# A change to a kernel

A Trainium2 kernel in raw Bass. Each change is traced through the code before it is run; then its result is given, and at the end why.

## The inputs

From the reference program:

~~~python
kernel_name = 'mk_gnn_resnorm_d4_gnn_r8_7e25ef'
~~~

The reference program's inputs, by name, type and shape:

~~~text
x: float32 [6250, 64]
src: int32 [206250]
dst: int32 [206250]
edge_attr_32: float32 [206250, 32]
edge_weight: float32 [206250]
edge_weight_n2: float32 [206250]
L0_gnn_W_low: float32 [64, 64]
L0_gnn_W_high: float32 [64, 64]
L0_gnn_W_mlp: float32 [64, 64]
L0_gnn_av_low: float32 [64, 1]
L0_gnn_av_high: float32 [64, 1]
L0_gnn_av_mlp: float32 [64, 1]
L0_gnn_att_vec: float32 [3, 3]
L1_gnn_u: float32 [16, 1]
L1_gnn_W1: float32 [97, 128]
L1_gnn_b1: float32 [128]
L1_gnn_W2: float32 [128, 64]
L1_gnn_b2: float32 [64]
L2_gnn_g: float32 [64, 256]
L2_gnn_mu: float32 [4, 2]
L2_gnn_sigma: float32 [4, 2]
L2_gnn_root: float32 [64, 64]
L2_gnn_bias: float32 [64]
L3_gnn_W1: float32 [64, 160]
L3_gnn_b1: float32 [64]
L3_gnn_W2: float32 [64, 64]
L3_gnn_b2: float32 [64]
L3_gnn_w_ih: float32 [192, 64]
L3_gnn_w_hh: float32 [192, 64]
L3_gnn_b_ih: float32 [192]
L3_gnn_b_hh: float32 [192]
~~~

## The kernel

This version passes the check below. Parts that the changes do not touch are left out, as marked.

~~~python
import concourse.bass as bass
from concourse import mybir
from contextlib import ExitStack
P = 128
CB = 32
BE = P * CB
SC = 9
SR = P * SC
NR = 4
SUB = 7
D = 64
F = 32
RW = F + 4
AT_DST, AT_LOW, AT_HIGH, AT_SRC = F, F + 1, F + 2, F + 3
HID = 128
W = 128
WS = 160
MW = 40
TB = 7
BIG = 3.0e38
EPS = 1e-5
# ... lines 22 to 26 left out
AX = mybir.AxisListType.X
# ... lines 28 to 32 left out
    tiles = -(-(n + 1) // P)
    tiles = -(-tiles // TB) * TB
    z = Names()
    z.n, z.e, z.NBK, z.EP = n, e, blocks, blocks * BE
    z.NT, z.NP, z.NB = tiles, tiles * P, tiles // TB
# ... lines 38 to 41 left out
    z.pairs = max(1, -(-(z.EP - 3 * 2048) // 4096))
# ... lines 43 to 46 left out
def at(g, size=1):
    return bass.ds(g * size, size)
def wait(eng, sem, value):
    if isinstance(value, int) and value <= 0:
        return
    eng.wait_ge(sem, value)
# ... lines 53 to 58 left out
def over_blocks(eng, blocks, body):
    if blocks > 1:
        with eng.Fori(0, blocks - 1) as b:
            body(b, True)
    body(blocks - 1, False)
def make(nc, ctx):
    def sb(name, shape, dt=fp32):
        return ctx.enter_context(nc.sbuf_tensor(name, shape, dt))
    def ps(name, shape, dt=fp32):
        return ctx.enter_context(nc.psum_tensor(name, shape, dt))
    def sem(name):
        return nc.alloc_semaphore(name)
    return sb, ps, sem
# ... lines 72 to 74 left out
        sb, ps, sem = make(nc, ctx)
# ... lines 76 to 98 left out
        ones_set = sem("ones_set")
# ... lines 100 to 114 left out
            def _(act):
                act.dma_start(src_g[:, :], a["src_rows"].rearrange("(g e) -> g e", g=NBK)).then_inc(rows_loaded, 16)
                act.dma_start(dst_i[:, :], a["dst_pc"]).then_inc(dst_loaded, 16)
                act.wait_ge(lo_ready, 1)
                act.dma_start(a["lo_d"], lo_b[:, :]).then_inc(lo_out, 16)
                act.wait_ge(lo_out, 16)
# ... lines 121 to 186 left out
    NT, NBK, HC = z.NT, z.NBK, CB // 2
    BK = 8
    with ExitStack() as ctx:
        sb, ps, sem = make(nc, ctx)
# ... lines 191 to 222 left out
        deg = ps("deg", [P, 512])[0:1, :]
# ... lines 224 to 525 left out
def grouping(nc, z, k, a):
    G = NR * z.NBK
    with ExitStack() as ctx:
        sb, ps, sem = make(nc, ctx)
# ... lines 530 to 535 left out
        first = ps("group_first", [P, 512])[:, 0:G]
# ... lines 537 to 540 left out
            def _(sp):
                for e, r in enumerate((0, SR - 1)):
                    sp.dma_start(ends[:, e, :, :], rows[:, :, r, AT_DST:AT_DST + 2]).then_inc(ends_in, 16)
            @block.tensor
            def _(pe):
                pe.wait_ge(ends_ready, 1)
                nc.tensor.matmul(first, k.ones[0:1, :], ends_f[:, 0, :], start=True, stop=True).then_inc(first_ready, 1)
# ... lines 548 to 604 left out
        sb, ps, sem = make(nc, ctx)
        row = [sb(f"r0_row{j}", [P, SC, RW]) for j in range(3)]
        xs = [sb(f"r0_x{j}", [P, SC, D]) for j in range(3)]
# ... lines 608 to 614 left out
        deg = sb("r0_deg", [1, z.NC])
        cols = [sb(f"r0_cols{j}", [1, MW], i32) for j in range(3)]
# ... lines 617 to 622 left out
        deg_turned, through = sem("r0_deg_turned"), sem("r0_through")
# ... lines 624 to 629 left out
        deg_in, free, val_ready, ones_set, deg_done, deg_out = (
            sem(n) for n in ("r0_deg_in", "r0_free", "r0_val_ready", "r0_ones_set", "r0_deg_done", "r0_deg_out"))
# ... lines 632 to 665 left out
            def _(act):
                count = n_windows(act, k)
                def body(n, m, b, j, r):
                    before = windows_before(act, z, k, m)
                    with act.Fori(0, count) as w:
                        act.wait_ge(onehot_ready[j], before + m + w + 1)
                        nc.scalar.activation(hot16[j][:, :], onehot[j][:, :, :].rearrange("p c w -> p (c w)"),
                                             ACT.Copy).then_inc(hot16_ready[j], 1)
                over_rounds(act, z, k, body)
# ... lines 675 to 746 left out
    mean = s[:, 0:TB]
    var = s[:, TB:2 * TB]
# ... lines 749 to 765 left out
def norm_scalar(nc, act, s, b, eps_in, eps_out):
    act.wait_ge(eps_in, b + 1)
    nc.scalar.activation(s[:, 2 * TB:3 * TB], s[:, TB:2 * TB], ACT.Sqrt).then_inc(eps_out, 1)
def layer0_nodes(nc, z, k, a):
    with ExitStack() as ctx:
        sb, ps, sem = make(nc, ctx)
# ... lines 772 to 777 left out
        xt = sb("xt", [D, TB * P])
        agg = sb("agg", [P, TB * P])
# ... lines 780 to 788 left out
        consts_in, x_in, staged, mm, relu, feats, sig, logit, expd, eps_in, eps_out, done = (
            sem(n) for n in ("consts_in", "x0_in", "staged", "branches_ready", "relu_ready", "feats_ready",
                             "sigmoid_ready", "logits_ready", "exp_ready", "var_ready", "std_ready", "x1_ready"))
        xt_in = sem("xt_in")
# ... lines 793 to 820 left out
                def stage(b):
                    sc.activation(agg[:, :], k.acc0[:, at(b, TB * P)], ACT.Copy).then_inc(staged, 1)
# ... lines 823 to 894 left out
        sb, ps, sem = make(nc, ctx)
# ... lines 896 to 905 left out
    NT = z.NT
    with ExitStack() as ctx:
        sb, ps, sem = make(nc, ctx)
        incl = sb("incl_t", [P, NT + 1])
        pairs = sb("pairs_f", [P, 1])
# ... lines 911 to 919 left out
            def _(pe):
                nc.tensor.matmul(below[:, :], k.after[:, :], k.cnt_sec[:, :], start=True, stop=True).then_inc(sums, 1)
                nc.tensor.matmul(total[:, :], k.ones[:, :], k.cnt_sec[:, :], start=True, stop=True).then_inc(sums, 1)
            @block.gpsimd
            def _(pool):
                pool.iota(steps_i[:, :], pattern=[[4096, z.pairs]], base=3 * 2048, channel_multiplier=0).then_inc(iotas, 1)
                pool.iota(trash_i[:, :], pattern=[[P, 3 * SC]], base=z.SR4, channel_multiplier=1).then_inc(iotas, 1)
# ... lines 927 to 958 left out
    NT = z.NT
    with ExitStack() as ctx:
        sb, ps, sem = make(nc, ctx)
# ... lines 962 to 966 left out
        lo = sb("s_lo", [P, SC])
        hi = sb("s_hi", [P, SC])
# ... lines 969 to 980 left out
        turned = ps("s_turned", [P, 2, 1024], bf16)
# ... lines 982 to 1044 left out
                def spread(n, j):
                    act.wait_ge(keys_ready, n + 1)
                    sc.activation(keys[:, :, :], key[j][:, :].unsqueeze(2).to_broadcast([P, SC, P]), ACT.Copy).then_inc(bc_in, 1)
                def copies(n):
                    act.wait_ge(turned_ready, n + 1)
                    sc.activation(lo_hot[:, 0:8 * P], turned[:, 0, :], ACT.Copy).then_inc(lo_hot_ready, 1)
                    sc.activation(lo_hot[:, 8 * P:SC * P], turned[:, 1, 0:(SC - 8) * P], ACT.Copy).then_inc(lo_hot_ready, 1)
# ... lines 1052 to 1061 left out
                def spread(n):
                    pe.wait_ge(bc_in, n + 1)
                    for c in range(SC):
                        last = mm(key_bc[:, c // 4, (c % 4) * P:(c % 4 + 1) * P], keys[:, c, :], k.ident[:, :], start=True, stop=True)
                    last.then_inc(bc_ready, 1)
# ... lines 1067 to 1151 left out
    S = TU * P
    with ExitStack() as ctx:
        sb, ps, sem = make(nc, ctx)
# ... lines 1155 to 1168 left out
        laid, key_laid, turned, keys_ready, same_ready, cut_ready, scanned, back_ready, st_ready, starts = (
            sem(n) for n in ("laid_out", "key_laid_out", "turned", "keys_ready", "same_ready", "cut_ready", "scanned", "back_ready", "st_ready", "store_starts"))
        with nc.Block() as block:
            @block.sync
            def _(sp):
                pairs = scan_pairs(sp, z, k)
                def step(j, b):
                    wait(sp, laid, j - 1)
                    wait(sp, key_laid, j - 1)
                    sp.sem_inc(starts, 1)
                    for q in range(4):
                        sp.dma_start(ld[b][:, q, :], quarter(a["sorted_d"], z, pairs, q, j)).then_inc(ld_in[b], 16)
                over_pairs(sp, pairs, step)
# ... lines 1182 to 1277 left out
def layer1_nodes(nc, z, k, a):
    Z = 3 * F + 2
    NB = z.NB
    with ExitStack() as ctx:
        sb, ps, sem = make(nc, ctx)
        ends = sb("ends", [P, z.NT, 2 * F])
        w1 = sb("l1_w1", [Z, HID])
        w2 = sb("l1_w2", [HID, D])
        b2 = sb("l1_b2", [P, D])
# ... lines 1287 to 1305 left out
        mean = part[:, 1, 0:TB]
        ends_in = [sem(f"ends_in{b}") for b in range(NB)]
        consts_in, edge_in, zb_ready, zt_ready, zt_copied, ht_ready, ht_copied, o_ready, o_read, eps_in, eps_out = (
            sem(n) for n in ("l1_consts", "edge_in", "zb_ready", "zt_ready", "zt_copied", "ht_ready", "ht_copied",
                             "o_ready", "o_read", "l1_var_ready", "l1_std_ready"))
        halves = ((0, 4), (4, TB))
        with nc.Block() as block:
# ... lines 1313 to 1324 left out
            def _(pool):
                for t in range(z.NT):
                    pool.indirect_dma_start(ends[:, t, :], None, a["scan_d"][:, :],
                                            bass.IndirectOffsetOnAxis(ap=k.end_i[:, t:t + 1], axis=0)).then_inc(ends_in[t // TB], 16)
            @block.vector
            def _(dve):
# ... lines 1331 to 1373 left out
                def features(b):
                    out, tiles = zb[b % 2], slice(b * TB, (b + 1) * TB)
# ... lines 1376 to 1389 left out
                def finish(b):
                    x = block_of(k, b)
                    var, std = s[:, 0:TB], s[:, TB:2 * TB]
# ... lines 1393 to 1417 left out
            def _(pe):
                def turn(b):
                    pe.wait_ge(zb_ready, b + 1)
                    for t in range(TB):
                        last = nc.tensor.transpose(zt_ps[:, t // 4, (t % 4) * P:(t % 4 + 1) * P], zb[b % 2][:, t, :], k.ident[:, :])
                    last.then_inc(zt_ready, 1)
# ... lines 1424 to 1439 left out
            def _(act):
# ... lines 1441 to 1445 left out
                def root(b):
                    act.wait_ge(eps_in, b + 1)
                    sc.activation(s[:, TB:2 * TB], s[:, 0:TB], ACT.Sqrt).then_inc(eps_out, 1)
# ... lines 1449 to 1456 left out
def block_of(k, b):
    return k.x[:, at(b, TB * D)].rearrange("p (t d) -> p t d", d=D)
def layer2(nc, z, k, a):
    with ExitStack() as ctx:
        sb, ps, sem = make(nc, ctx)
# ... lines 1462 to 1470 left out
def layer2_tables(nc, z, k, a):
    with ExitStack() as ctx:
        sb, ps, sem = make(nc, ctx)
# ... lines 1474 to 1476 left out
        root = sb("root_deg", [P, z.NT])
# ... lines 1478 to 1482 left out
        consts_in, deg_ready, root_ready, diff_ready, gain_ready, scaled_ready, starts = (
            sem(n) for n in ("l2_consts", "late_deg_ready", "root_ready", "diff_ready", "gain_ready", "scaled_ready", "l2_starts"))
        xg_ready, xg_out, part_ready, left_ready = (sem(n) for n in ("xg_ready", "xg_out", "part_ready", "left_ready"))
        with nc.Block() as block:
            @block.sync
            def _(sp):
                sp.dma_start(mu[:, :, :], a["L2_gnn_mu"].unsqueeze(0).to_broadcast([P, 4, 2])).then_inc(consts_in, 16)
                sp.dma_start(sigma[:, :, :], a["L2_gnn_sigma"].unsqueeze(0).to_broadcast([P, 4, 2])).then_inc(consts_in, 16)
                sp.wait_ge(xg_ready, 2)
                sp.dma_start(a["xg_d"].rearrange("(t p) w -> p t w", p=P), xg[:, :, :]).then_inc(xg_out, 16)
                sp.wait_ge(xg_out, 16)
            @block.gpsimd
            def _(pool):
                pool.tensor_copy(xg[:, :, 0:D], k.x[:, :].rearrange("p (t d) -> p t d", d=D)).then_inc(xg_ready, 1)
# ... lines 1497 to 1514 left out
            def _(dve):
# ... lines 1516 to 1543 left out
                def scale(b):
                    for kk in range(4):
                        v.tensor_tensor(scaled[b % 2][:, :, kk, :], block_of(k, b),
                                        gain[:, 0, b * TB:(b + 1) * TB, kk:kk + 1].to_broadcast([P, TB, D]),
                                        ALU.mult).then_inc(scaled_ready, 1)
                def rest(b, s, source):
# ... lines 1550 to 1560 left out
def layer2_edges(nc, z, k, a):
    NBK, NT = z.NBK, z.NT
    NS = NT // SUB
    with ExitStack() as ctx:
        sb, ps, sem = make(nc, ctx)
        row = [sb(f"g_row{j}", [P, SC, RW]) for j in range(3)]
        xs = [sb(f"g_x{j}", [P, SC, D + 4]) for j in range(3)]
# ... lines 1568 to 1573 left out
        cols = sb("g_cols", [1, MW], i32)
# ... lines 1575 to 1581 left out
        turned, copied = sem("g_drel_turned"), sem("g_drel_copied")
# ... lines 1583 to 1586 left out
        with nc.Block() as block:
# ... lines 1588 to 1662 left out
            def _(dve):
# ... lines 1664 to 1692 left out
                def body(n, m, b, j, r):
# ... lines 1694 to 1701 left out
                    with dve.Fori(0, count) as w:
                        col = dve.value_load(cols[0:1, bass.ds(w, 1)], min_val=0, max_val=z.NP)
# ... lines 1704 to 1712 left out
def layer2_nodes(nc, z, k, a):
    with ExitStack() as ctx:
        sb, ps, sem = make(nc, ctx)
# ... lines 1716 to 1718 left out
        agg = sb("l2_agg", [P, 2, TB * P])
        xs = sb("l2_xs", [P, TB * D])
        xt = sb("l2_xt", [D, TB * P])
# ... lines 1722 to 1724 left out
        xt_ps = ps("l2_xt_ps", [D, 2, 512])
        pb = ps("l2_pb", [P, 5, 512])
        consts_in, staged, turned, xt_ready, mm, products_read, eps_in, eps_out, done = (
            sem(n) for n in ("l2n_consts", "l2_staged", "l2_turned", "l2_xt_ready", "l2_products", "l2_products_read", "l2_var_ready",
                             "l2_std_ready", "x3_ready"))
        halves = ((0, 4), (4, TB))
        with nc.Block() as block:
            @block.sync
            def _(sp):
                gv = a["L2_gnn_g"].rearrange("i (h two d) -> two i h d", h=2, two=2)
                for two in range(2):
                    sp.dma_start(g_w[two * D:(two + 1) * D, :, :], gv[two]).then_inc(consts_in, 16)
                sp.dma_start(root_w[:, :], a["L2_gnn_root"]).then_inc(consts_in, 16)
                sp.dma_start(bias[:, :], a["L2_gnn_bias"].rearrange("(a h) -> a h", a=1).to_broadcast([P, D])).then_inc(consts_in, 16)
            @block.scalar
            def _(act):
                sc = nc.scalar
                def stage(b):
                    sc.activation(xs[:, :], k.x[:, at(b, TB * D)], ACT.Copy).then_inc(staged, 1)
                    sc.activation(agg[:, 0, :], k.acc0[:, at(b, TB * P)], ACT.Copy).then_inc(staged, 1)
                    sc.activation(agg[:, 1, :], k.acc1[:, at(b, TB * P)], ACT.Copy).then_inc(staged, 1)
                def block_(b, more):
                    act.wait_ge(turned, b + 1)
                    for h, (t0, t1_) in enumerate(halves):
                        sc.activation(xt[:, t0 * P:t1_ * P], xt_ps[:, h, 0:(t1_ - t0) * P], ACT.Copy).then_inc(xt_ready, 1)
                    if more:
                        stage(b + 1)
                    norm_scalar(nc, act, s, b, eps_in, eps_out)
                stage(0)
                over_blocks(act, z.NB, block_)
            @block.tensor
            def _(pe):
                pe.wait_ge(consts_in, 16 * 4)
                pe.sem_inc(products_read, 1)
                with pe.Fori(0, z.NB) as b:
                    pe.wait_ge(staged, b * 3 + 3)
                    pe.wait_ge(products_read, b + 1)
                    for i in range(TB):
                        col = slice(i * P, (i + 1) * P)
# ... lines 1764 to 1770 left out
                    last.then_inc(turned, 1)
                    pe.wait_ge(xt_ready, b * 2 + 2)
# ... lines 1773 to 1777 left out
            def _(dve):
                v = nc.vector
                dve.wait_ge(consts_in, 16 * 4)
                with dve.Fori(0, z.NB) as b:
# ... lines 1782 to 1794 left out
                    dve.drain()
                    v.tensor_tensor(y[:, :, :], y[:, :, :], bias[:, :].unsqueeze(1).to_broadcast([P, TB, D]), ALU.add)
                    dve.drain()
                    v.scalar_tensor_tensor(out=y[:, :, :], in0=y[:, :, :], scalar=0.0, in1=block_of(k, b), op0=ALU.max, op1=ALU.add)
# ... lines 1799 to 1827 stand in the diff
        halves = ((0, 4), (4, TB))
        with nc.Block() as block:
            @block.sync
            def _(sp):
# ... lines 1832 to 1843 stand in the diff
                    sp.wait_ge(parts_ready, b + 1)
# ... lines 1845 to 1859 stand in the diff
                    dve.wait_ge(pq_ready, 2 * (b + 1))
                    v.tensor_copy(part[:, :, 0, :], q)
                    dve.drain()
                    v.tensor_tensor(left[:, :, :], q, part[:, :, 0, :], ALU.subtract)
# ... lines 1864 to 1866 left out
                    v.tensor_tensor(left[:, :, :], left[:, :, :], part[:, :, 1, :], ALU.subtract)
                    dve.drain()
                    v.tensor_copy(part[:, :, 2, :], left[:, :, :]).then_inc(parts_ready, 1)
# ... lines 1870 to 1902 stand in the diff
    NS = NT // SUB
    SA = 4
    SB = SUB - SA
    LAG = 3
    RING = LAG + 1
    with ExitStack() as ctx:
        sb, ps, sem = make(nc, ctx)
# ... lines 1910 to 1921 left out
        parts = [sb(f"m_parts{u}", [P, SUB, 4 * D], bf16) for u in range(RING)]
# ... lines 1923 to 1929 left out
        cols = sb("m_cols", [1, MW], i32)
# ... lines 1931 to 1949 left out
        with nc.Block() as block:
            @block.sync
            def _(sp):
                sp.wait_ge(consts_set, 1)
                for c in range(SA):
                    sp.dma_start(w_four[c * F:(c + 1) * F, c * D:(c + 1) * D], a["L3_gnn_W1"][2 * D:2 * D + F, :]).then_inc(consts_in, 16)
# ... lines 1956 to 1998 left out
            def _(pe):
                mm, turn = nc.tensor.matmul, nc.tensor.transpose
# ... lines 2001 to 2006 left out
                def turn_in(n, j, u):
                    pe.wait_ge(copied, n * (2 * NS) + (2 * u + 3))
                    first, second = u * SUB * F, (u * SUB + SA) * F
# ... lines 2010 to 2086 left out
            def _(act):
                sc = nc.scalar
                def copies(n, u):
                    act.wait_ge(turned, n * NS + (u + 1))
                    act.wait_ge(pre_ready, n * NS + (u + NS))
                    sc.activation(ea_t[u % 2][:, 0:P], ea_ps[u % 2][:, 0:P], ACT.Copy).then_inc(copied, 1)
                    sc.activation(ea_t[u % 2][0:SB * F, P:2 * P], ea_ps[u % 2][0:SB * F, P:2 * P], ACT.Copy).then_inc(copied, 1)
# ... lines 2094 to 2106 left out
                def body(n, m, b, j, r):
                    copies(n, 0)
                    for u in range(NS):
# ... lines 2110 to 2117 left out
                        if u == 3:
                            act.wait_ge(turned_s, n + 1)
                            sc.activation(ea_s[:, 0:2 * P], pre_s[:, 0, 0:2 * P], ACT.Copy).then_inc(copied_s, 1)
                            sc.activation(ea_s[0:(SC - 8) * F, 2 * P:3 * P], pre_s[0:(SC - 8) * F, 0, 2 * P:3 * P], ACT.Copy).then_inc(copied_s, 1)
# ... lines 2122 to 2130 left out
            def _(dve):
# ... lines 2132 to 2148 left out
                def take_high(n, u):
                    dve.wait_ge(hi_ready, n * NS + (u + 1))
                    v.scalar_tensor_tensor(left[u % RING][:, :].rearrange("p (s d) -> p s d", d=D),
                                           hid[u % 3][:, :].rearrange("p (s d) -> p s d", d=D), 0.0,
                                           parts[u % RING][:, :, 0:D], ALU.max, ALU.subtract).then_inc(left_ready, 1)
                def take_middle(n, u):
                    dve.wait_ge(mid_ready, n * NS + (u + 1))
                    v.tensor_tensor(parts[u % RING][:, :, 2 * D:3 * D], left[u % RING][:, :].rearrange("p (s d) -> p s d", d=D),
                                    parts[u % RING][:, :, D:2 * D], ALU.subtract).then_inc(lo_ready, 1)
# ... lines 2158 to 2183 left out
                def body(n, m, b, j, r):
# ... lines 2185 to 2187 left out
                    for u in range(NS):
# ... lines 2189 to 2206 left out
                        if u == 4:
                            dve.drain()
                            dve.wait_ge(pre_s_ready, n + 2)
                            for h, part in ((0, slice(0, 8 * D)), (1, slice(8 * D, SC * D))):
# ... lines 2211 to 2216 left out
                    with dve.Fori(0, count) as w:
                        col = dve.value_load(cols[0:1, bass.ds(w, 1)], min_val=0, max_val=z.NP)
                        v.tensor_scalar(rel[:, :], rel[:, :], -float(WS), None, ALU.add)
                        dve.wait_ge(win_ready, before + w + 1)
                        v.tensor_tensor(k.acc0[0:D, bass.ds(col, WS)], win_s[:, :], k.acc0[0:D, bass.ds(col, WS)], ALU.add)
                        dve.drain()
                        expand()
                    dve.wait_ge(hid_used, n * NS + (2 * NS + 1))
                    v.tensor_tensor(k.acc0[:, bass.ds(base, W)], win[:, :], k.acc0[:, bass.ds(base, W)], ALU.add).then_inc(fast_ready, 1)
# ... lines 2226 to 2367 stand in the diff
        sb, ps, sem = make(nc, ctx)
        k = Names()
        k.x = sb("x_nodes", [P, z.NT * D])
        k.sq = sb("squares", [P, TB, D])
        k.acc0 = sb("acc0", [P, z.NC])
        k.ones = sb("ones", [P, P])
        k.ident = sb("ident", [P, P])
        k.before = sb("before", [P, P])
        k.after = sb("after", [P, P])
# ... lines 2377 to 2395 left out
        dram = lambda name, shape, dt=fp32: nc.dram_tensor(name, shape, dt).ap()
        a["span_d"] = dram("span_d", (z.NBK, 2))
        a["lo_d"] = dram("lo_d", (z.NBK, BE), bf16)
        a["pay_d"] = dram("pay_d", (z.grid_rows + z.sec_rows, RW))
        a["drel_d"] = dram("drel_d", (NR * z.NBK + 1, P, z.NT))
        a["drow_d"] = dram("drow_d", (NR * z.NBK, z.NT, P), bf16)
        a["deg_w_d"] = dram("deg_w_d", (z.NC,))
# ... lines 2403 to 2408 stand in the diff
        a["parts_d"] = dram("parts_d", (z.NC, 3 * D), bf16)
        with nc.cleanup_on_exit():
            with ExitStack() as early:
                sb, ps, sem = make(nc, early)
                k.total = sb("total", [P, z.NT * F])
                k.most = sb("most", [P, z.NT * F])
                with ExitStack() as edges:
                    sb, ps, sem = make(nc, edges)
                    k.lo, k.hi, k.cell, k.near = (sb(m, [P, z.NBK * CB]) for m in ("lo", "hi", "cell", "near"))
                    setup(nc, z, k, a)
                    placing(nc, z, k, a)
                grouping(nc, z, k, a)
                layer0_rest(nc, z, k, a)
# ... lines 2422 to 2430 stand in the diff
    import concourse.bacc as bacc
    from concourse import mybir as mb
    from concourse.bass_utils import run_bass_kernel_spmd as run
    n, e = inputs['x'].shape[0], inputs['src'].shape[0]
    z = sizes(n, e)
    def rows(array, count, fill):
        array = np.ascontiguousarray(array)
        padded = np.full((count,) + array.shape[1:], fill, array.dtype)
        padded[:array.shape[0]] = array
        return padded
    def packed(count, ea, dst, low, high, src):
        bits = np.zeros((count, RW), np.int32)
        bits[:, 0:F] = ea.view(np.int32)
        bits[:, AT_DST] = dst
# ... lines 2445 to 2451 left out
    src, dst = np.ascontiguousarray(inputs['src']), np.ascontiguousarray(inputs['dst'])
# ... lines 2453 to 2482 left out
~~~

## The check

Each version is built for the chip and then run in the instruction-level simulator with its race detector on. The run must end, and the outputs must be finite and agree with the reference within bounds. A version can fail by a data race, a semaphore race, a deadlock, NaN or inf, wrong values, a read of memory that it has not written, or a refusal by the build. The simulator fills memory that was never written with NaN and refuses most reads of bytes that still belong to an earlier tile. The race detector takes semaphore waits and drains, with what follows from them, as order. Queue order serves between TensorE's matmuls and transposes, except in the row-tile case below; on another engine it does not order a compute instruction's write after an earlier compute instruction's read, whatever the distance. It also counts as data races, when nothing orders them, two engines on one PSUM bank and 32-partition quadrant, reads included; two matmuls from different row tiles of one tiling mode into one bank and quadrant; and two Pool instructions in which different Q7 cores both read or both write the same 16 partitions, the cores being counted from each operand's start partition. A wait on an engine's compute instruction covers its earlier compute instructions. Most reads of SBUF or PSUM bytes last written under another tensor's name are refused, padding included.

## Change 1, to the kernel above

~~~diff
--- before.py
+++ after.py
@@ -1799,29 +1799,36 @@
                     dve.drain()
                     v.tensor_tensor(y[:, :, :], y[:, :, :], block_of(k, b), ALU.add)
                     norm_vector(nc, dve, k, y, s, b, eps_in, eps_out, done)
-def layer3(nc, z, k, a):
+def layer3(nc, z, k, a, out):
     with ExitStack() as ctx:
         sb, ps, sem = make(nc, ctx)
         k.pq = sb("pq", [P, z.NT, 2 * D])
+        k.wx = sb("l3_wx", [D + 3, 4 * D])
+        k.wc = sb("l3_wc", [P, 3 * D])
         layer3_tables(nc, z, k, a)
         layer3_edges(nc, z, k, a)
-        layer3_nodes(nc, z, k, a)
+        layer3_nodes(nc, z, k, a, out)
 def layer3_tables(nc, z, k, a):
     with ExitStack() as ctx:
         sb, ps, sem = make(nc, ctx)
         w = sb("l3_w_nodes", [D + 1, 2 * D])
-        xs = sb("l3_xs", [P, TB * D])
-        xt = sb("l3_xt", [D + 1, TB * P])
+        w2 = sb("l3_w2", [D, 2 * D])
+        w_ih = sb("l3_w_ih", [D, 3 * D])
+        b2 = sb("l3_b2", [D, D + 3])
+        xt = [sb(f"l3_xt{b}", [D + 2, TB * P]) for b in range(2)]
         zero = sb("l3_zero", [P, 3 * D], bf16)
         parts = [sb(f"parts{b}", [P, TB, 3, D], bf16) for b in range(2)]
         left = sb("left", [P, TB, D])
-        parts_ready = sem("parts_ready")
-        xt_ps = ps("l3_xt_ps", [D, 2, 512])
-        pq_ps = ps("pq_ps", [P, 2, 512])
-        consts_in, staged, turned, xt_ready, products, pq_ready, one_set, zero_out, pq_out = (
-            sem(n) for n in ("l3_consts", "l3_staged", "l3_turned", "l3_xt_ready", "l3_products", "pq_ready", "one_set",
-                             "zero_out", "pq_out"))
+        xt_ps = [ps(f"l3_xt_ps{b}", [D, 2, 512]) for b in range(2)]
+        pq_ps = [ps(f"pq_ps{b}", [P, 2, 512]) for b in range(2)]
+        w_ps = [pq_ps[1][:, 0, 0:3 * D], pq_ps[1][0:D + 3, 1, 0:3 * D]]
+        (consts_in, w_in, turned, xt_ready, products, pq_ready, rows_set, zero_set, zero_out, deg_out, pq_out, parts_ready,
+         w_mixed, wc_kept, wx_kept) = (
+            sem(n) for n in ("l3_consts", "l3_w_in", "l3_turned", "l3_xt_ready", "l3_products", "pq_ready", "l3_rows_set",
+                             "l3_zero_set", "zero_out", "l3_deg_out", "pq_out", "parts_ready", "l3_w_mixed", "l3_wc_kept",
+                             "l3_wx_kept"))
         parts_out = [sem(f"parts_out{b}") for b in range(2)]
+        xt_out = [sem(f"l3_xt_out{b}") for b in range(2)]
         pv = a["from_src_d"].rearrange("(b t p) d -> b p t d", p=P, t=TB)
         qv = a["from_dst_d"][0:z.NP, :].rearrange("(b t p) d -> b p t d", p=P, t=TB)
         rv = a["parts_d"][0:z.NP, :].rearrange("(b t p) d -> b p t d", p=P, t=TB)
@@ -1832,12 +1839,15 @@
                 sp.dma_start(w[0:D, 0:D], a["L3_gnn_W1"][0:D, :]).then_inc(consts_in, 16)
                 sp.dma_start(w[0:D, D:2 * D], a["L3_gnn_W1"][D:2 * D, :]).then_inc(consts_in, 16)
                 sp.dma_start(w[D:D + 1, 0:D], a["L3_gnn_b1"].rearrange("(a h) -> a h", a=1)).then_inc(consts_in, 16)
-                sp.wait_ge(one_set, 2)
+                sp.wait_ge(zero_set, 1)
                 sp.dma_start(a["parts_d"][z.NP:z.NP + P, :], zero[:, :]).then_inc(zero_out, 16)
                 sp.dma_start(a["parts_d"][z.NP + P:z.NC, :], zero[0:z.NC - z.NP - P, :]).then_inc(zero_out, 16)
                 sp.dma_start(a["from_dst_d"][z.NP:z.NP + P, :], zero[:, 0:2 * D].bitcast(fp32)).then_inc(zero_out, 16)
                 sp.dma_start(a["from_dst_d"][z.NP + P:z.NC, :], zero[0:z.NC - z.NP - P, 0:2 * D].bitcast(fp32)).then_inc(zero_out, 16)
+                sp.wait_ge(rows_set, 5)
                 for b in range(z.NB):
+                    sp.wait_ge(xt_ready, 2 * b + 2)
+                    sp.dma_start(a["xt_d"][0:D + 2, b * TB * P:(b + 1) * TB * P], xt[b % 2][:, :]).then_inc(xt_out[b % 2], 16)
                     sp.wait_ge(pq_ready, 2 * (b + 1))
                     sp.dma_start(pv[b], k.pq[:, b * TB:(b + 1) * TB, 0:D]).then_inc(pq_out, 16)
                     sp.dma_start(qv[b], k.pq[:, b * TB:(b + 1) * TB, D:2 * D]).then_inc(pq_out, 16)
@@ -1845,15 +1855,36 @@
                     sp.dma_start(rv[b], parts[b % 2][:, :, :, :].rearrange("p t s d -> p t (s d)")).then_inc(parts_out[b % 2], 16)
                 for b in range(2):
                     wait(sp, parts_out[b], (z.NB + 1 - b) // 2 * 16)
+                    wait(sp, xt_out[b], (z.NB + 1 - b) // 2 * 16)
                 sp.wait_ge(pq_out, 32 * z.NB)
                 sp.wait_ge(zero_out, 64)
+            @block.gpsimd
+            def _(pool):
+                pool.wait_ge(rows_set, 3)
+                pool.dma_start(a["xt_d"][D + 2:D + 3, :], a["deg_d"].rearrange("(a n) -> a n", a=1)).then_inc(deg_out, 16)
+                pool.dma_start(w2[:, 0:D], a["L3_gnn_W2"]).then_inc(w_in, 16)
+                pool.dma_start(w2[:, D:2 * D], a["L3_gnn_W2"]).then_inc(w_in, 16)
+                pool.dma_start(w_ih[:, :], a["L3_gnn_w_ih"]).then_inc(w_in, 16)
+                pool.dma_start(b2[:, D + 2:D + 3], a["L3_gnn_b2"].rearrange("(h a) -> h a", a=1)).then_inc(w_in, 16)
+                pool.dma_start(k.wx[0:D, 0:2 * D], a["L3_gnn_w_hh"][:, 0:2 * D]).then_inc(w_in, 16)
+                pool.dma_start(k.wx[0:D, 3 * D:4 * D], a["L3_gnn_w_hh"][:, 2 * D:3 * D]).then_inc(w_in, 16)
+                b_hh = a["L3_gnn_b_hh"].rearrange("(a h) -> a h", a=1)
+                pool.dma_start(k.wx[D:D + 1, 0:2 * D], b_hh[:, 0:2 * D]).then_inc(w_in, 16)
+                pool.dma_start(k.wx[D:D + 1, 3 * D:4 * D], b_hh[:, 2 * D:3 * D]).then_inc(w_in, 16)
+                pool.dma_start(k.wx[D + 1:D + 2, 0:3 * D], a["L3_gnn_b_ih"].rearrange("(a h) -> a h", a=1)).then_inc(w_in, 16)
+                pool.wait_ge(deg_out, 16)
             @block.vector
             def _(dve):
                 v = nc.vector
-                v.memset(zero[:, :], 0.0).then_inc(one_set, 1)
-                v.memset(xt[D:D + 1, :], 1.0).then_inc(one_set, 1)
-                v.memset(w[D:D + 1, D:2 * D], 0.0).then_inc(one_set, 1)
-                v.memset(k.acc0[:, :], 0.0).then_inc(one_set, 1)
+                v.memset(zero[:, :], 0.0).then_inc(zero_set, 1)
+                v.memset(w[D:D + 1, D:2 * D], 0.0).then_inc(rows_set, 1)
+                v.memset(b2[:, 0:D + 2], 0.0).then_inc(rows_set, 1)
+                v.memset(k.wx[:, :], 0.0).then_inc(rows_set, 1)
+                v.memset(xt[0][D:D + 2, :], 1.0).then_inc(rows_set, 1)
+                v.memset(xt[1][D:D + 2, :], 1.0).then_inc(rows_set, 1)
+                v.memset(k.acc0[:, :], 0.0)
+                dve.wait_ge(w_mixed, 2)
+                v.tensor_tensor(k.wx[:, 0:3 * D], k.wx[:, 0:3 * D], w_ps[1], ALU.add).then_inc(wx_kept, 1)
                 for b in range(z.NB):
                     part, q = parts[b % 2], k.pq[:, b * TB:(b + 1) * TB, D:2 * D]
                     wait(dve, parts_out[b % 2], b // 2 * 16)
@@ -1870,33 +1901,49 @@
             @block.scalar
             def _(act):
                 sc = nc.scalar
+                def copies(b):
+                    act.wait_ge(turned, b + 1)
+                    wait(act, xt_out[b % 2], b // 2 * 16)
+                    wait(act, products, b - 1)
+                    for h, (t0, t1_) in enumerate(halves):
+                        sc.activation(xt[b % 2][0:D, t0 * P:t1_ * P], xt_ps[b % 2][:, h, 0:(t1_ - t0) * P],
+                                      ACT.Copy).then_inc(xt_ready, 1)
+                copies(0)
+                act.wait_ge(w_mixed, 2)
+                sc.activation(k.wc[:, :], w_ps[0], ACT.Copy).then_inc(wc_kept, 1)
                 for b in range(z.NB):
-                    wait(act, turned, b)
-                    sc.activation(xs[:, :], k.x[:, b * TB * D:(b + 1) * TB * D], ACT.Copy).then_inc(staged, 1)
-                    act.wait_ge(turned, b + 1)
-                    wait(act, products, b)
-                    for h, (t0, t1_) in enumerate(halves):
-                        sc.activation(xt[0:D, t0 * P:t1_ * P], xt_ps[:, h, 0:(t1_ - t0) * P], ACT.Copy).then_inc(xt_ready, 1)
+                    if b + 1 < z.NB:
+                        copies(b + 1)
                     act.wait_ge(products, b + 1)
                     for h, (t0, t1_) in enumerate(halves):
                         sc.activation(k.pq[:, b * TB + t0:b * TB + t1_, :],
-                                      pq_ps[:, h, 0:(t1_ - t0) * P].rearrange("p (t d) -> p t d", d=P), ACT.Copy).then_inc(pq_ready, 1)
+                                      pq_ps[b % 2][:, h, 0:(t1_ - t0) * P].rearrange("p (t d) -> p t d", d=P), ACT.Copy).then_inc(pq_ready, 1)
             @block.tensor
             def _(pe):
-                pe.wait_ge(consts_in, 16 * 3)
-                pe.wait_ge(one_set, 3)
-                for b in range(z.NB):
-                    pe.wait_ge(staged, b + 1)
-                    wait(pe, xt_ready, 2 * b)
+                def turn(b):
+                    wait(pe, xt_ready, 2 * (b - 1))
                     for i in range(TB):
-                        last = nc.tensor.transpose(xt_ps[:, i // 4, (i % 4) * P:(i % 4 + 1) * P], xs[:, i * D:(i + 1) * D],
+                        t = b * TB + i
+                        last = nc.tensor.transpose(xt_ps[b % 2][:, i // 4, (i % 4) * P:(i % 4 + 1) * P], k.x[:, t * D:(t + 1) * D],
                                                    k.ident[:, :])
                     last.then_inc(turned, 1)
+                turn(0)
+                pe.wait_ge(w_in, 16 * 9)
+                pe.wait_ge(rows_set, 5)
+                nc.tensor.matmul(w_ps[0], w2[:, :], w_ih[:, :], start=True, stop=True).then_inc(w_mixed, 1)
+                nc.tensor.matmul(w_ps[1], b2[:, :], w_ih[:, :], start=True, stop=True).then_inc(w_mixed, 1)
+                pe.wait_ge(consts_in, 16 * 3)
+                for b in range(z.NB):
+                    if b + 1 < z.NB:
+                        turn(b + 1)
                     pe.wait_ge(xt_ready, 2 * b + 2)
-                    wait(pe, pq_ready, 2 * b)
+                    if b == 1:
+                        pe.wait_ge(wc_kept, 1)
+                        pe.wait_ge(wx_kept, 1)
+                    wait(pe, pq_ready, 2 * (b - 1))
                     for i in range(TB):
-                        last = nc.tensor.matmul(pq_ps[:, i // 4, (i % 4) * P:(i % 4 + 1) * P], xt[:, i * P:(i + 1) * P], w[:, :],
-                                                start=True, stop=True)
+                        last = nc.tensor.matmul(pq_ps[b % 2][:, i // 4, (i % 4) * P:(i % 4 + 1) * P],
+                                                xt[b % 2][0:D + 1, i * P:(i + 1) * P], w[:, :], start=True, stop=True)
                     last.then_inc(products, 1)
 def layer3_edges(nc, z, k, a):
     NBK, NT = z.NBK, z.NT
@@ -2226,142 +2273,133 @@
                     dve.sem_inc(free, 1)
                 over_rounds(dve, z, k, body)
                 dve.drain()
-def layer3_nodes(nc, z, k, a):
-    GT = 4 * D
+def layer3_nodes(nc, z, k, a, out):
+    full, rest = z.n // P, z.n % P
+    early = z.NB - 2
     with ExitStack() as ctx:
         sb, ps, sem = make(nc, ctx)
-        w2 = sb("l3_w2", [P, D])
-        b2 = sb("l3_b2", [1, D])
-        deg = sb("l3_deg", [1, z.NP])
-        dg = sb("l3_dg", [1, TB * P])
-        w_ih = sb("l3_w_ih", [D + 1, 3 * D])
-        w_hh = sb("l3_w_hh", [D + 1, 3 * D])
-        xs = sb("n_xs", [P, TB * D])
-        xt = sb("n_xt", [D + 1, TB * P])
-        hs = sb("n_hs", [P, TB * P])
-        agg = sb("n_agg", [D + 1, TB * P])
-        rz = sb("n_rz", [P, TB, 2 * D])
-        nn = sb("n_n", [P, TB, D])
+        xt = sb("n_xt", [D + 3, z.NP])
+        rz = [sb(f"n_rz{b}", [P, TB, 2 * D]) for b in range(2)]
+        nn = [sb(f"n_n{b}", [P, TB, D]) for b in range(2)]
+        sq = [sb(f"n_sq{b}", [P, TB, D]) for b in range(2)]
         y = sb("y3", [P, TB, D])
-        s = sb("s3", [P, 3 * TB])
-        xt_ps = ps("n_xt_ps", [D, 2, 512])
-        agg_ps = ps("n_agg_ps", [D, 2, 512])
-        gates = ps("gates", [P, 4, 512])
-        (consts_in, ones_set, staged, turned, copied, summed, gates_ready, rz_ready, n_ready, n_done, eps_in, eps_out, done) = (
-            sem(n) for n in ("n_consts", "n_ones", "n_staged", "n_turned", "n_copied", "n_summed", "gates_ready", "rz_ready",
-                             "n_ready", "n_done", "n_var_ready", "n_std_ready", "x4_ready"))
+        mean = sb("n_mean", [P, TB])
+        var = sb("n_var", [P, z.NT])
+        std = sb("n_std", [P, z.NT])
+        gates = [ps(f"gates{h}", [P, 4, 4 * D]) for h in range(2)]
+        xt_in = [sem(f"n_xt_in{b}") for b in range(z.NB)]
+        gates_ready, rz_ready, n_ready, n_done, y_ready, sq_ready, var_ready, std_ready, done, out_done = (
+            sem(n) for n in ("gates_ready", "rz_ready", "n_ready", "n_done", "n_y_ready", "n_sq_ready", "n_var_ready",
+                             "n_std_ready", "x4_ready", "out_done"))
         halves = ((0, 4), (4, TB))
+        parts = ((0, early * TB), (early * TB, z.NT))
+        def nodes_of(b):
+            return k.x[:, b * TB * D:(b + 1) * TB * D].rearrange("p (t d) -> p t d", d=D)
         with nc.Block() as block:
             @block.sync
             def _(sp):
-                sp.dma_start(w2[0:D, :], a["L3_gnn_W2"]).then_inc(consts_in, 16)
-                sp.dma_start(w2[D:2 * D, :], a["L3_gnn_W2"]).then_inc(consts_in, 16)
-                sp.dma_start(deg[:, :], a["deg_d"].rearrange("(a n) -> a n", a=1)).then_inc(consts_in, 16)
-                sp.dma_start(w_ih[0:D, :], a["L3_gnn_w_ih"]).then_inc(consts_in, 16)
-                sp.dma_start(w_hh[0:D, :], a["L3_gnn_w_hh"]).then_inc(consts_in, 16)
-                sp.dma_start(b2[:, :], a["L3_gnn_b2"].rearrange("(a h) -> a h", a=1)).then_inc(consts_in, 16)
-                sp.dma_start(w_ih[D:D + 1, :], a["L3_gnn_b_ih"].rearrange("(a h) -> a h", a=1)).then_inc(consts_in, 16)
-                sp.dma_start(w_hh[D:D + 1, :], a["L3_gnn_b_hh"].rearrange("(a h) -> a h", a=1)).then_inc(consts_in, 16)
-            def gate(i, lo, hi):
-                o = (i % 2) * GT
-                return gates[:, i // 2, o + lo:o + hi]
-            def pairs(lo, hi):
-                six = gates[:, 0:3, :].rearrange("p a (b n) -> p a b n", b=2)[:, :, :, lo:hi]
-                return ((six, slice(0, 6)), (gates[:, 3, lo:hi], slice(6, 7)))
+                for b in range(z.NB):
+                    cols = slice(b * TB * P, (b + 1) * TB * P)
+                    sp.dma_start(xt[:, cols], a["xt_d"][:, cols]).then_inc(xt_in[b], 16)
+                begun = 0
+                for b in range(z.NB):
+                    sp.wait_ge(done, b + 1)
+                    t0, t1_ = b * TB, min((b + 1) * TB, full)
+                    if t1_ > t0:
+                        sp.dma_start(out[t0 * P:t1_ * P, :].rearrange("(t p) d -> p t d", p=P),
+                                     k.x[:, t0 * D:t1_ * D].rearrange("p (t d) -> p t d", d=D)).then_inc(out_done, 16)
+                        begun += 1
+                    if rest and t0 <= full < t0 + TB:
+                        sp.dma_start(out[full * P:z.n, :], k.x[0:rest, full * D:(full + 1) * D]).then_inc(out_done, 16)
+                        begun += 1
+                sp.wait_ge(out_done, 16 * begun)
+            @block.tensor
+            def _(pe):
+                for b in range(z.NB):
+                    pe.wait_ge(xt_in[b], 16)
+                    for h, (t0, t1_) in enumerate(halves):
+                        wait(pe, n_ready, 2 * (b - 1) + h + 1)
+                        for i in range(t0, t1_):
+                            col = slice((b * TB + i) * P, (b * TB + i + 1) * P)
+                            nc.tensor.matmul(gates[h][:, i - t0, :], xt[:, col], k.wx[:, :], start=True, stop=False)
+                            last = nc.tensor.matmul(gates[h][:, i - t0, 0:3 * D], k.acc0[:, col], k.wc[:, :], start=False, stop=True)
+                        last.then_inc(gates_ready, 1)
             @block.scalar
             def _(act):
                 sc = nc.scalar
-                def stage(b):
-                    sc.activation(xs[:, :], k.x[:, at(b, TB * D)], ACT.Copy).then_inc(staged, 1)
-                    sc.activation(hs[:, :], k.acc0[:, at(b, TB * P)], ACT.Copy).then_inc(staged, 1)
-                    sc.activation(dg[:, :], deg[:, at(b, TB * P)], ACT.Copy).then_inc(staged, 1)
-                def copies(b):
-                    act.wait_ge(turned, b + 1)
+                def square(b):
+                    act.wait_ge(y_ready, b + 1)
+                    sc.activation(sq[b % 2][:, :, :], nodes_of(b), ACT.Square).then_inc(sq_ready, 1)
+                def root(i):
+                    lo, hi = parts[i]
+                    act.wait_ge(var_ready, i + 1)
+                    sc.activation(std[:, lo:hi], var[:, lo:hi], ACT.Sqrt).then_inc(std_ready, 1)
+                for b in range(z.NB):
+                    wait(act, y_ready, b - 1)
                     for h, (t0, t1_) in enumerate(halves):
-                        sc.activation(xt[0:D, t0 * P:t1_ * P], xt_ps[:, h, 0:(t1_ - t0) * P], ACT.Copy).then_inc(copied, 1)
-                        sc.activation(agg[0:D, t0 * P:t1_ * P], agg_ps[:, h, 0:(t1_ - t0) * P], ACT.Copy).then_inc(copied, 1)
-                def block_(b, more):
-                    if more:
-                        stage(b + 1)
-                    act.wait_ge(gates_ready, b + 1)
-                    for src, tiles in pairs(0, 2 * D):
-                        if tiles.start:
-                            dst = rz[:, 6, :]
-                        else:
-                            dst = rz[:, 0:6, :].rearrange("p (a b) n -> p a b n", b=2)
-                        sc.activation(dst, src, ACT.Sigmoid).then_inc(rz_ready, 1)
-                    act.wait_ge(n_ready, b + 2)
-                    sc.activation(nn[:, :, :], nn[:, :, :], ACT.Tanh).then_inc(n_done, 1)
-                    if more:
-                        copies(b + 1)
-                    norm_scalar(nc, act, s, b, eps_in, eps_out)
-                act.wait_ge(consts_in, 16 * 8)
-                stage(0)
-                copies(0)
-                over_blocks(act, z.NB, block_)
-            @block.tensor
-            def _(pe):
-                pe.wait_ge(consts_in, 16 * 8)
-                pe.wait_ge(ones_set, 2)
-                pe.sem_inc(n_ready, 1)
-                with pe.Fori(0, z.NB) as b:
-                    pe.wait_ge(staged, b * 3 + 3)
-                    pe.sem_inc(summed, 1)
-                    for h, (t0, t1_) in enumerate(halves):
-                        nc.tensor.matmul(agg_ps[:, h, 0:(t1_ - t0) * P], w2[:, :], hs[:, t0 * P:t1_ * P], start=True, stop=False)
-                        nc.tensor.matmul(agg_ps[:, h, 0:(t1_ - t0) * P], b2[:, :], dg[:, t0 * P:t1_ * P], start=False, stop=True)
-                    for i in range(TB):
-                        last = nc.tensor.transpose(xt_ps[:, i // 4, (i % 4) * P:(i % 4 + 1) * P], xs[:, i * D:(i + 1) * D],
-                                                   k.ident[:, :])
-                    last.then_inc(turned, 1)
-                    pe.wait_ge(copied, b * 4 + 4)
-                    pe.wait_ge(n_ready, b + 1)
-                    for i in range(TB):
-                        col = slice(i * P, (i + 1) * P)
-                        nc.tensor.matmul(gate(i, 0, 2 * D), agg[:, col], w_ih[:, 0:2 * D], start=True, stop=False)
-                        nc.tensor.matmul(gate(i, 0, 2 * D), xt[:, col], w_hh[:, 0:2 * D], start=False, stop=True)
-                        nc.tensor.matmul(gate(i, 2 * D, 3 * D), agg[:, col], w_ih[:, 2 * D:3 * D], start=True, stop=True)
-                        last = nc.tensor.matmul(gate(i, 3 * D, 4 * D), xt[:, col], w_hh[:, 2 * D:3 * D], start=True, stop=True)
-                    last.then_inc(gates_ready, 1)
-                pe.wait_ge(summed, z.NB)
+                        act.wait_ge(gates_ready, 2 * b + h + 1)
+                        sc.activation(rz[b % 2][:, t0:t1_, :], gates[h][:, 0:t1_ - t0, 0:2 * D], ACT.Sigmoid).then_inc(rz_ready, 1)
+                    act.wait_ge(n_ready, 2 * b + 2)
+                    sc.activation(nn[b % 2][:, :, :], nn[b % 2][:, :, :], ACT.Tanh).then_inc(n_done, 1)
+                    if b:
+                        square(b - 1)
+                root(0)
+                square(z.NB - 1)
+                root(1)
             @block.vector
             def _(dve):
                 v = nc.vector
-                v.memset(xt[D:D + 1, :], 1.0).then_inc(ones_set, 1)
-                v.memset(agg[D:D + 1, :], 1.0).then_inc(ones_set, 1)
-                def tiles_of(x, tiles):
-                    return x[:, 6, :] if tiles.start else x[:, 0:6, :].rearrange("p (a b) n -> p a b n", b=2)
-                with dve.Fori(0, z.NB) as b:
-                    dve.drain()
-                    dve.wait_ge(rz_ready, b * 2 + 2)
-                    for src, tiles in pairs(3 * D, 4 * D):
-                        v.tensor_tensor(tiles_of(nn, tiles), src, tiles_of(rz[:, :, 0:D], tiles), ALU.mult)
-                    dve.drain()
-                    for (src, tiles), inc in zip(pairs(2 * D, 3 * D), (0, 1)):
-                        last = v.tensor_tensor(tiles_of(nn, tiles), src, tiles_of(nn, tiles), ALU.add)
-                    dve.drain().then_inc(n_ready, 1)
+                def candidates(b):
+                    for h, (t0, t1_) in enumerate(halves):
+                        dve.wait_ge(rz_ready, 2 * b + h + 1)
+                        n = nn[b % 2][:, t0:t1_, :]
+                        v.tensor_tensor(n, gates[h][:, 0:t1_ - t0, 3 * D:4 * D], rz[b % 2][:, t0:t1_, 0:D], ALU.mult)
+                        dve.drain()
+                        v.tensor_tensor(n, gates[h][:, 0:t1_ - t0, 2 * D:3 * D], n, ALU.add).then_inc(n_ready, 1)
+                def mix(b):
+                    x, n = nodes_of(b), nn[b % 2][:, :, :]
                     dve.wait_ge(n_done, b + 1)
-                    v.tensor_tensor(y[:, :, :], block_of(k, b), nn[:, :, :], ALU.subtract)
-                    dve.drain()
-                    v.tensor_tensor(y[:, :, :], y[:, :, :], rz[:, :, D:2 * D], ALU.mult)
-                    dve.drain()
-                    v.tensor_tensor(y[:, :, :], y[:, :, :], nn[:, :, :], ALU.add)
-                    dve.drain()
-                    v.tensor_tensor(y[:, :, :], y[:, :, :], block_of(k, b), ALU.add)
-                    norm_vector(nc, dve, k, y, s, b, eps_in, eps_out, done)
-def write_out(nc, z, k, out):
-    with ExitStack() as ctx:
-        sb, ps, sem = make(nc, ctx)
-        out_done = sem("out_done")
-        full, rest = z.n // P, z.n % P
-        with nc.Block() as block:
-            @block.sync
-            def _(sp):
-                sp.dma_start(out[0:full * P, :].rearrange("(t p) d -> p t d", p=P),
-                             k.x[:, 0:full * D].rearrange("p (t d) -> p t d", d=D)).then_inc(out_done, 16)
-                if rest:
-                    sp.dma_start(out[full * P:z.n, :], k.x[0:rest, full * D:(full + 1) * D]).then_inc(out_done, 16)
-                sp.wait_ge(out_done, 16 + 16 * (rest > 0))
+                    v.tensor_tensor(y[:, :, :], x, n, ALU.subtract)
+                    v.tensor_tensor(x, x, n, ALU.add)
+                    dve.drain()
+                    v.tensor_tensor(y[:, :, :], y[:, :, :], rz[b % 2][:, :, D:2 * D], ALU.mult)
+                    dve.drain()
+                    v.tensor_tensor(x, x, y[:, :, :], ALU.add)
+                    dve.drain()
+                    v.tensor_reduce(mean[:, :], x, AX, ALU.add)
+                    dve.drain()
+                    v.scalar_tensor_tensor(out=x, in0=mean[:, :].unsqueeze(2).to_broadcast([P, TB, D]), scalar=-1.0 / D, in1=x,
+                                           op0=ALU.mult, op1=ALU.add).then_inc(y_ready, 1)
+                def spread(b):
+                    dve.wait_ge(sq_ready, b + 1)
+                    v.tensor_reduce(var[:, b * TB:(b + 1) * TB], sq[b % 2][:, :, :], AX, ALU.add)
+                def variances(i):
+                    lo, hi = parts[i]
+                    dve.drain()
+                    v.tensor_scalar(var[:, lo:hi], var[:, lo:hi], 1.0 / D, EPS, ALU.mult, ALU.add).then_inc(var_ready, 1)
+                def scale(i, first, last):
+                    lo, hi = parts[i]
+                    dve.wait_ge(std_ready, i + 1)
+                    v.reciprocal(std[:, lo:hi], std[:, lo:hi])
+                    dve.drain()
+                    for b in range(first, last):
+                        x = nodes_of(b)
+                        v.tensor_tensor(x, x, std[:, b * TB:(b + 1) * TB].unsqueeze(2).to_broadcast([P, TB, D]),
+                                        ALU.mult).then_inc(done, 1)
+                for b in range(z.NB):
+                    candidates(b)
+                    if b > 0:
+                        mix(b - 1)
+                    if b > 1:
+                        spread(b - 2)
+                variances(0)
+                mix(z.NB - 1)
+                spread(z.NB - 2)
+                spread(z.NB - 1)
+                variances(1)
+                scale(0, 0, early)
+                scale(1, early, z.NB)
+                dve.drain()
 def build(nc, n, e, a, out, stop=None):
     z = sizes(n, e)
     with ExitStack() as ctx:
@@ -2403,6 +2441,7 @@
         a["sorted_d"] = dram("sorted_d", (z.SR4 + 3 * SR, RW))
         a["scan_d"] = dram("scan_d", (z.scan_rows, 2 * F))
         a["deg_d"] = dram("deg_d", (z.NP,))
+        a["xt_d"] = dram("xt_d", (D + 3, z.NP))
         a["xg_d"] = dram("xg_d", (z.NP, D + 4))
         a["from_src_d"] = dram("from_src_d", (z.NP, D))
         a["from_dst_d"] = dram("from_dst_d", (z.NC, D))
@@ -2422,9 +2461,8 @@
                 layer0_nodes(nc, z, k, a)
                 layer1(nc, z, k, a)
         layer2(nc, z, k, a)
-        layer3(nc, z, k, a)
-        write_out(nc, z, k, out)
-_TRANSPOSED = ('L3_gnn_W1', 'L3_gnn_W2', 'L3_gnn_w_ih', 'L3_gnn_w_hh')
+        layer3(nc, z, k, a, out)
+_TRANSPOSED = ('L3_gnn_W1', 'L3_gnn_w_ih', 'L3_gnn_w_hh')
 _DATA = ['x', 'src', 'dst', 'edge_attr_32', 'edge_weight', 'edge_weight_n2']
 def kernel(**inputs):
     import numpy as np
~~~

### Trace

1. Hunks in order.
   - `layer3` gains `out`, `k.wx` [67,256] and `k.wc` [128,192].
   - `layer3_tables` gets two `xt` buffers, `w2`, `w_ih`, `b2`, and two-bank pairs `xt_ps[0..1]` and `pq_ps[0..1]`. It also gets new semaphores and `w_ps` views inside `pq_ps[1]`.
   - Its sync queue stores `xt` to `a["xt_d"]`. A Pool block loads weights and the degree row. Vector sets rows and folds `w_ps[1]` into `k.wx`.
   - Its scalar and tensor loops are skewed by one block.
   - `layer3_nodes` is rewritten around `gates[0..1]`, with doubled `rz`, `nn` and `sq`, a single `y`, and in-place updates of `k.x`.
   - `write_out` is absorbed into it, `xt_d` is declared, and W2 leaves `_TRANSPOSED`.

2. Tables, weight fold. Does every byte have a writer? `w_in` counts nine DMAs: two for `w2`, then `w_ih`, `b2`, two for `w_hh`, two for `b_hh`, one for `b_ih`. `pe.wait_ge(w_in, 16 * 9)` is the full count. The DMAs into `k.wx` follow `pool.wait_ge(rows_set, 3)`, which is the memset of `k.wx` (order: `w`, `b2`, `wx`, `xt[0]`, `xt[1]`). The Vector add waits for `w_mixed` 2, which follows `w_in`. All of `k.wx` is therefore written and ordered before the add.

3. Algebra. The old path computed `w2.T @ hs` and then multiplied by `w_ih`, so the combined weight is the sum over o of W2t[i,o]·w_ih[o,g]. The new stationary operand must be [o,i], that is W2 untransposed, which is what its removal from `_TRANSPOSED` gives. Copying it twice side by side makes 128 rows for the two halves of `acc0`. In `b2` only column 66 is nonzero, so only row 66 of `wx` receives b2·w_ih, and row 66 of `xt` is the degree. Rows 64 and 65 are ones against `b_hh` and `b_ih`. The n gate keeps b_ih in columns 128:192 and b_hh in 192:256. The values agree.

4. PSUM in tables: `xt_ps` 2×2 banks plus `pq_ps` 2×2 banks make 8, the full memory. Scalar reads `w_ps[0]` in bank 0 of `pq_ps[1]`, and Vector reads `w_ps[1]` in bank 1. Tensor writes that pair again only at b=1, behind `wc_kept` and `wx_kept`.

5. Tables ring and deadlock.
   - b=0: PE `turn(0)`, weight matmuls, `turn(1)`, then `xt_ready` 2. ACT: `copies(0)`, `w_mixed` 2, `copies(1)`, `products` 1.
   - b=2: `turn(3)` waits for `xt_ready` 4, which `copies(1)` reached. ACT's `copies(3)` waits for `xt_out[1]` 16 and `products` 2.
   - The store of block 1 needs `xt_ready` 4 and sync's block 0 work (`pq_ready` 2, `parts_ready` 1), all issued earlier.
   - The matmul of b waits for `pq_ready` 2(b-1), the last read of that pair.
   - Last trip: no further turn. The final waits on `xt_out` match (NB+1-b)//2 stores.

   No cycle appears.

6. Does `k.acc0`'s memset lose needed order with its increment? No printed line waited for the fourth `one_set`. The later `parts_ready` increments on the same engine cover the memset, and sync waits for them before the block ends.

7. Nodes, tensor and PSUM. `gates[h]` is [P,4,256] fp32, 4 KiB, so two banks each. The first matmul of each pair writes 256 columns inside one bank. The second, with `start=False`, adds to 192 of them; columns 192:256 are complete after the first. The next tile's `start=True` clears only bits of finished groups. Both operands start at partition 0 with K of 67 and 128, so no two row tiles meet. The first of the pair has `stop=False` for columns 192:256; on the chip, the Trainium skill's PSUM page states, `last_mm` has no effect.

8. Reuse of `gates`: at b=1, h=0 PE waits for `n_ready` 1, the second Vector read of `gates[0]`. Vector had waited for `rz_ready`, so the Scalar read is covered too. At b=1, h=1 it waits for 2. This closes the bank conflicts.

9. Reuse across engines.
   - `rz[b%2]`: ACT waits for `y_ready` b-1, the end of `mix(b-2)`.
   - `sq`: `square(b-1)` waits for `y_ready` b, issued by `mix(b-1)` after `spread(b-3)`.
   - `nn`: `mix(b-2)` has a drain after its last read of `n`.
   - Tail: `variances(0)` covers blocks 0..NB-3, all spread in the loop. ACT then runs `root(0)`, `square(NB-1)`, `root(1)` against `mix(NB-1)`, the spreads and `variances(1)`. There is no cycle. `u == 4` in a loop over NS = NB implies NB of at least 5, so `early` is positive.

10. Inside `mix`, Vector against itself. The instructions after `dve.wait_ge(n_done, b + 1)` are:
    - `v.tensor_tensor(y[:, :, :], x, n, ALU.subtract)`, which reads x = `nodes_of(b)`;
    - `v.tensor_tensor(x, x, n, ALU.add)`, which writes the same x.

    Is anything between them? The first `dve.drain()` comes after the second instruction, and there is no semaphore wait. The first reads `k.x[:, b*448:(b+1)*448]` and the second overwrites exactly those bytes. Both are on Vector, where queue order is not accepted for a write after an earlier read. The Vector page of the Trainium skill describes a pipeline flush between operations but also says it is not a visibility fence. The old code wrote `y` throughout, so it never overwrote an input in the next instruction without a drain.

11. Could the n_done wait supply the order? It precedes both instructions, so it orders nothing between them. The pair occurs for b=0, a middle b and b=NB-1 alike, on every schedule.

12. Other Vector self-hazards in nodes. `y` is rewritten by the next `mix`, whose last reader (`x + y`) is followed by a drain. `mean` is rewritten after the drains in `candidates` or `variances(0)`. `reciprocal` of `std` is followed by a drain before use. These close.

13. Output and space. Each store waits for `done` b+1, and the final wait is 16·`begun`. In nodes, `n_xt` takes the same NP·4 bytes per partition as the removed `l3_deg`, and the small buffers shrink. The edges phase grows by 1,792 bytes for `wx` and `wc`. Its total, like the total of semaphores, rests on left-out lines and is not decided here.

14. Weighing. The build shows no refusal in the printed lines, and the tables phase is ordered. The first fault met is the undrained read of x followed by the write of x in `mix(0)`, certain on every schedule. The values would probably be right on an in-order Vector engine, but the race detector should report this pair. The forecast is a data race on `k.x`.

Verdict before the run: it fails with a data race (chance of passing: 10 in 100).

### Result

The version passed the check. It also gave the right result on a Trainium2 chip.

## Why change 1 passed

A near version failed with a data race:

~~~text
RaceCondition: Single-core race (core 0)
READ(l3_xt0) without proper synchronization with prior op WRITE(l3_xt0) which is DVE instruction #6349, but this READ is only synchronized with DVE instructions through #6345. The current op is SDMA packets on HWDGE queue of SP (qSPDynamicHW) engines 0,1,2,3,4,5,6,7,8,9,10 (#848 on engine 0).
Prior Instruction I-14567 : DVE Memset out=[dt.float32@l3_xt0_set+57344:[[896, 2], [1, 896]]] mode=Const constant=1065353216  update:S[l3_rows_set]++1
[cut]
~~~

From that version to this one:

~~~diff
--- before.py
+++ after.py
@@ -1845,4 +1845,5 @@
                 sp.dma_start(a["from_dst_d"][z.NP:z.NP + P, :], zero[:, 0:2 * D].bitcast(fp32)).then_inc(zero_out, 16)
                 sp.dma_start(a["from_dst_d"][z.NP + P:z.NC, :], zero[0:z.NC - z.NP - P, 0:2 * D].bitcast(fp32)).then_inc(zero_out, 16)
+                sp.wait_ge(rows_set, 5)
                 for b in range(z.NB):
                     sp.wait_ge(xt_ready, 2 * b + 2)
~~~

The place that could most easily have broken is the new store of `xt[b % 2][:, :]` to `a["xt_d"]`. It reads 66 rows with two writers: ACT copies rows 0 to 63, and Vector sets rows 64 and 65 to 1.0. For block 0, of the two writers, `sp.wait_ge(xt_ready, 2 * b + 2)` covers only ACT. For block 0 ACT waits on `turned`, and `turn(0)` now runs before `pe.wait_ge(rows_set, 5)`, so no path leads back to the memsets. `sp.wait_ge(rows_set, 5)` supplies it: the five increments are the memsets of `w`, `b2`, `k.wx`, `xt[0]` and `xt[1]`.

The near version lacks only that line. Its message names the pair: the offset 57344 is 64 × 896, row D of `xt[0]`. Sync was ordered only through Vector #6345, which fits the `zero` memset behind `zero_set`; counting on, `xt[0]` is #6349. The read's 11 engines fit 66 rows, whose largest divisor up to 16 is 11.

The pair in `mix`, `y = x - n` then `x = x + n`, was not reported. No message says why. By the Trainium skill, Vector's queue is strict FIFO, and a flush normally separates two ops, though an op that is not held may start earlier; the staleness it measured between two ops is for reads after writes. The chip run agrees.

The trace in hindsight. Step 10 went wrong, and step 14 rested the verdict on it. Step 10 took `v.tensor_tensor(x, x, n, ALU.add)` after `v.tensor_tensor(y[:, :, :], x, n, ALU.subtract)` as a certain report. The stated check does not count queue order for a write after a read, but the pass shows that this pair is not reported, and nothing printed gives the reason. The step also used the skill's warning that the flush is no visibility fence, which concerns a later read of written data; here the later op overwrites bytes that the earlier one only read. The skill reports no measured harm from such an overwrite by a later Vector op.

No step visited `sp.wait_ge(rows_set, 5)` before the sync loop. Step 2 counted `rows_set` only for Pool's wait at 3, and step 5 treated the `xt` store as a question of deadlock. Listing both writers of `xt[0]`, then following `xt_ready` back through `copies(0)` to `turn(0)`, would have shown that this line alone orders the first store after Vector's memset.

To carry over. When a change adds a DMA that reads a tile filled by two engines, trace each writer to the issuing queue on the first trip, especially where another engine's wait on one writer has been moved later. Keep the skill's stale-read warning for Vector apart from an overwrite of bytes that an earlier Vector op only read.
